# A change to a kernel

A Trainium2 kernel in raw Bass. Each change is traced through the code before it is run; then its result is given, and at the end why.

## The inputs

From the reference program:

~~~python
kernel_name = 'mk_adaln_attn_ffn_d2_seqx_r4_74af43'
~~~

The reference program's inputs, by name, type and shape:

~~~text
x: float32 [4, 512, 512]
fside_BxSxS_0: float32 [4, 512, 512]
cond_512: float32 [4, 128]
L0_cond_w: float32 [512]
L0_cond_u: float32 [512]
L0_attn_in_proj_w: float32 [2320, 512]
L0_attn_conv_w: float32 [1280, 4]
L0_attn_conv_b: float32 [1280]
L0_attn_dt_bias: float32 [16]
L0_attn_A_log: float32 [16]
L0_attn_D_skip: float32 [16]
L0_attn_norm_w: float32 [1024]
L0_attn_out_proj_w: float32 [512, 1024]
L0_cond2_w: float32 [512]
L0_cond2_u: float32 [512]
L0_ffn_gate_w: float32 [8, 512]
L0_ffn_gate_b: float32 [8]
L0_ffn_w1: float32 [8, 1024, 512]
L0_ffn_b1: float32 [8, 1024]
L0_ffn_w2: float32 [8, 512, 512]
L0_ffn_b2: float32 [8, 512]
L1_cond_w: float32 [512]
L1_cond_u: float32 [512]
L1_attn_w_q: float32 [512, 2048]
L1_attn_w_kv: float32 [512, 1024]
L1_attn_w_dense: float32 [2048, 512]
L1_cond2_w: float32 [512]
L1_cond2_u: float32 [512]
L1_ffn_gate_w: float32 [1408, 512]
L1_ffn_up_w: float32 [1408, 512]
L1_ffn_down_w: float32 [512, 1408]
L1_ffn_gate_s: float32 [1408]
L1_ffn_up_s: float32 [1408]
L1_ffn_down_s: float32 [512]
~~~

## The kernel

This version passes the check below. Parts that the changes do not touch are left out, as marked.

~~~python
from contextlib import ExitStack
import numpy as np
import concourse.bass as bass
from concourse import mybir
F32, F32R, BF16, I32 = mybir.dt.float32, mybir.dt.float32r, mybir.dt.bfloat16, mybir.dt.int32
ALU, ACT, AX = mybir.AluOpType, mybir.ActivationFunctionType, mybir.AxisListType
P = 128
BATCH, T, C = 4, 512, 512
KC = C // P
TB = T // P
N_GATES = 4
TILES = BATCH * KC
EXP30 = float(np.exp(np.float32(30.0)))
HEADS_M, HD, D_IN = 16, 64, 1024
XC = D_IN // P
N_CONV = XC + 2
IN_COLS = 2 * D_IN + 2 * P + HEADS_M
DT_COL = 2 * D_IN + 2 * P
PAIRS = HEADS_M // 2
EPS = 1e-5
E, I_MOE = 8, 512
M_PIECES, M_PIECE = 3, KC * I_MOE
# ... lines 23 to 34 left out
SCALE = DH ** -0.5
# ... lines 36 to 43 left out
COLS = {}
_at = 0
for _name, _n in (("u", 16), ("w", 16), ("conv_w", 4 * N_CONV), ("conv_b", N_CONV), ("norm_w", XC), ("d_skip", XC),
                  ("gate_s", FS), ("up_s", FS), ("down_s", KC)):
    COLS[_name] = _at
    _at += _n
N_COLS = _at
N_ROWS = 2 * HEADS_M + E
G_VEC = KC
# ... lines 53 to 63 left out
def network(nc, xT, fT, condT, cols_d, rows_d, w_in_d, w_out_d, moe_d, gw_d, bias_d, rc_d, att_d, ffn_d, outT):
    g_dram = nc.dram_tensor("gates", (N_GATES * TILES, P, T), F32, kind="Internal").ap()
    u_dram = nc.dram_tensor("u_tok", (TOKENS, C), F32, kind="Internal").ap()
    y_dram = nc.dram_tensor("y_slot", (NBLK * P, C), F32, kind="Internal").ap()
# ... lines 68 to 70 left out
    with ctx:
        def sem(name):
            return ctx.enter_context(nc.semaphore(name))
        def sb(name, shape, dt=F32, stack=ctx):
            return stack.enter_context(nc.sbuf_tensor(name, shape, dt))
        XT = sb("XT", [P, KC, BATCH * T])
        cols = sb("cols", [P, N_COLS])
        rows = sb("rows", [P, N_ROWS])
        u_all = sb("u_all", [P, N_GATES * TILES])
        decay = sb("decay", [P, N_GATES * TILES])
        oscale = sb("oscale", [P, N_GATES * TILES])
# ... lines 82 to 85 left out
        ident_b = sb("ident_b", [P, P], BF16)
        ones = sb("ones", [P, P])
        sel_h = sb("sel_h", [P, HEADS_M], F32R)
# ... lines 89 to 98 left out
        def col(name, i):
            return cols[:, COLS[name] + i:COLS[name] + i + 1]
# ... lines 101 to 109 left out
        with ExitStack() as s:
            w_out = sb("w_out", [P, XC, C], F32, s)
            um = sb("um", [P, KC, T], F32, s)
            xa = sb("xa", [P, XC, T], F32, s)
            xdt = sb("xdt", [P, TB, D_IN], F32, s)
            state = sb("state", [P, TB - 1, D_IN], F32, s)
            w_in = sb("w_in", [P, KC, IN_COLS], F32, s)
            tri = sb("tri", [P, P], F32, s)
            neg4 = sb("neg4", [P, TB, P], BF16, s)
            sel_p = sb("sel_p", [P, PAIRS, P], F32R, s)
            bT = sb("bT", [P, T], F32, s)
            cT = sb("cT", [P, T], F32, s)
            b_tok = sb("b_tok", [P, TB, P], F32, s)
            cb = sb("cb", [P, TB, P], F32, s)
# ... lines 124 to 131 stand in the diff
                sb(f"dt{i}", [P, NB], F32, s) for i in range(13))
# ... lines 133 to 140 stand in the diff
            m_stage = sb("m_stage", [P, MOE_W], F32, s)
            mw = sb("mw", [P, 2, 2, MOE_W], F32R, s)
            ug = sb("ug", [P, 3, C], F32, s)
# ... lines 144 to 223 left out
        g_clamped, ob_read = sem("g_clamped"), sem("ob_read")
        g_exp, g_vec, g_pool, pre_in = sem("g_exp"), sem("g_vec"), sem("g_pool"), sem("pre_in")
        gm_fetched, x_tanh, u_ready = sem("gm_fetched"), sem("x_tanh"), sem("u_ready")
        g_fetched = [sem(f"g_fetched{b}") for b in range(BATCH)]
# ... lines 228 to 239 stand in the diff
        out_done, x_added = sem("out_done"), sem("x_added")
        lgt_done, lgt_copied, lgt_used, ut_T = sem("lgt_done"), sem("lgt_copied"), sem("lgt_used"), sem("ut_T")
        ut_copied = [sem(f"ut_copied{i}") for i in range(2)]
# ... lines 243 to 269 left out
            sem("f_down"), sem("fx_acc"))
        stored = sem("stored")
        FIRST, FIRST_DMA = 1, 16
# ... lines 273 to 278 stand in the diff
        S_, TT_, PP = bank[0:3], bank[3:5], bank[5:8]
        FG, FU, FD = bank[0:2], bank[2:4], bank[4:8]
        S_AT = [(2, 256, 256), (2, 0, 256), (1, 0, 384), (0, 0, 512)]
# ... lines 282 to 291 left out
            def inc(self, ins):
                ins.then_inc(self.s, 1)
                self.n += 1
            def wait(self):
                self.eng.wait_ge(self.s, self.base + self.n)
        CONV_ORDER = [XC, XC + 1] + list(range(XC))
        Q_BANK, C_BANK, D_BANK, KV_BANK = [1, 0, 1, 1], [0, 2, 2, 2], [2, 0, 1, 2], 0
# ... lines 299 to 306 stand in the diff
                sp.wait_ge(s, count - per * (BATCH - 1 - b))
                sp.dma_start(o_view[:, :, b * T:(b + 1) * T], XT[:, :, b * T:(b + 1) * T]).then_inc(stored, 16)
                n += 16
# ... lines 310 to 318 left out
        def g_store(eng, k, s):
            eng.wait_ge(g_pool, k * P_PAIR + P_PAIR)
            dst = g_dram[bass.ds(k * 2 + G_VEC, 2)].rearrange("o p t -> p o t")
            eng.dma_start(dst, g_values(s)).then_inc(g_out[min(s, LATE)], 16)
        def gate_sums(eng, st, d, o, v, ek, eu, e, f):
            d_t = d.to_broadcast([P, T])
            combined, scan = eng.scalar_tensor_tensor, eng.tensor_tensor_scan
            st.inc(combined(ek, ek, EXP30, ek, ALU.min, ALU.min))
            st.wait()
            st.inc(combined(e, ek, 1.0, v, ALU.mult, ALU.mult))
            st.inc(scan(f, d_t, ek, 0.0, ALU.mult, ALU.add))
            st.wait()
            st.inc(combined(v, eu, EXP30, v, ALU.min, ALU.mult))
            st.inc(scan(ek[:, ::-1], d_t, ek[:, ::-1], 0.0, ALU.mult, ALU.add))
            st.wait()
            st.inc(combined(ek[:, 1:T], f[:, 0:T - 1], d, ek[:, 1:T], ALU.mult, ALU.add))
            st.wait()
            st.inc(scan(f, d_t, e, 0.0, ALU.mult, ALU.add))
            st.inc(combined(eu, eu, EXP30, ek, ALU.min, ALU.add))
            st.wait()
            st.inc(scan(e[:, ::-1], d_t, e[:, ::-1], 0.0, ALU.mult, ALU.add))
            st.inc(eng.tensor_scalar(eu, eu, 1e-8, o, ALU.max, ALU.mult))
            st.wait()
            st.inc(combined(e[:, 1:T], f[:, 0:T - 1], d, e[:, 1:T], ALU.mult, ALU.add))
            st.wait()
            st.inc(combined(v, v, 1.0, e, ALU.mult, ALU.add))
# ... lines 345 to 354 left out
        def gate_exps(eng, k, s, t):
# ... lines 356 to 363 left out
            A(ek, v, ACT.Exp).then_inc(g_exp, 1)
            A(eu, v, ACT.Exp, bias=u_all[:, bass.ds(k * 2 + (G_VEC + t), 1)]).then_inc(g_exp, 1)
# ... lines 366 to 370 left out
        def gate_forward(eng, k, s, t, i):
# ... lines 372 to 374 left out
            d = decay[:, bass.ds(k * 2 + (G_VEC + t), 1)].to_broadcast([P, T])
# ... lines 376 to 380 left out
        def gate_backward(eng, k, s, t, i):
# ... lines 382 to 384 left out
            d = decay[:, bass.ds(k * 2 + (G_VEC + t), 1)].to_broadcast([P, T])
# ... lines 386 to 392 left out
        def gate_dens(eng, k, s):
            for t in range(2):
                _, e, _, eu = g_tile(s, t)
                eng.wait_ge(g_pool, k * P_PAIR + P_ADDED[t])
                nc.vector.tensor_scalar(e, eu, 1e-8, oscale[:, bass.ds(k * 2 + (G_VEC + t), 1)], ALU.max, ALU.mult).then_inc(g_vec, 1)
        def gate_inverse(eng, k, s, half=None):
            r = g_tile(s, 1)[2]
            eng.wait_ge(g_pool, k * P_PAIR + P_DENS)
            if half is None:
                nc.vector.reciprocal(r, r).then_inc(g_vec, 2)
            else:
                o = slice(half * (T // 2), (half + 1) * (T // 2))
                nc.vector.reciprocal(r[:, o], r[:, o]).then_inc(g_vec, 1)
# ... lines 406 to 448 left out
        def mamba_pair(b, r):
            return b * G_MAMBA + (1 + r), (1 + r) % 2
# ... lines 451 to 454 left out
        pre_v, pre_ek = ([pre_buf(i + o) for i in range(KC)] for o in (0, KC))
        pre_eu = [state[:, i // 2, (i % 2) * T:(i % 2 + 1) * T] for i in range(KC)]
        block = ctx.enter_context(nc.Block())
        @block.sync
        def _(sp):
            for counted in (*g_out, gm_fetched):
                sp.sem_inc(counted, FIRST_DMA)
            sp.dma_start(cols[:], cols_d).then_inc(loaded, 16)
# ... lines 463 to 465 left out
            for i in range(KC):
                sp.dma_start(pre_v[i], fT[i]).then_inc(pre_in, 16)
# ... lines 468 to 471 left out
            def gates(b, last):
# ... lines 473 to 480 left out
                sp.wait_ge(z_done, FIRST + PAIRS * (b + 1))
# ... lines 482 to 487 left out
            def fetch_gate(layer, b, dst, fetched):
# ... lines 489 to 497 left out
                sp.dma_start(dst, src).then_inc(fetched, 16)
# ... lines 499 to 561 left out
        def _(pool):
# ... lines 563 to 627 left out
            def gather_out(a):
                if a >= TB:
                    pool.wait_ge(cb_T, a - 3 if a < TB + 2 else a - 1)
                dst = og2 if 2 <= a < TB else og
                for k in range(2):
                    nc.gpsimd.indirect_dma_start(
                        dst[:, a % 2, k, :], None, y_dram,
# ... lines 635 to 665 left out
        def _(act):
# ... lines 667 to 673 left out
            A(dec0[:], cols[:, COLS["w"]:COLS["w"] + 16], ACT.Exp).then_inc(setup_act, 1)
            act.wait_ge(setup_act, 1)
            A(dec0[:], dec0[:], ACT.Exp, scale=-1.0).then_inc(setup_act, 1)
            A(a_neg[:], rows[:, HEADS_M:2 * HEADS_M], ACT.Exp).then_inc(setup_act, 1)
            act.wait_ge(setup_mm, 1)
            A(tf[:], bank[0][:, 0:BATCH], ACT.Tanh, scale=0.5).then_inc(setup_act, 1)
            def gate(pair, t):
                gate_exps(act, *pair, t)
            act.wait_ge(setup_step, SETUP_STEPS)
# ... lines 683 to 685 left out
            for i in range(KC):
                A(pre_ek[i], pre_v[i], ACT.Exp).then_inc(setup_act, 1)
                A(pre_eu[i], pre_v[i], ACT.Exp, bias=u_all[:, i:i + 1]).then_inc(setup_act, 1)
                if i < 2:
                    gate((0, 0), i)
            def tanh_x(k, b, dst, reused):
                if reused is not None:
                    act.wait_ge(u_ready, FIRST + reused)
                A(dst, XT[:, :, tok(b)], ACT.Tanh, scale=0.5).then_inc(x_tanh, 1)
            act.wait_ge(pre_in, 16 * KC + 16)
            for j in range(XC):
                A(w_out[:, j, :], w_out[:, j, :], ACT.Copy, scale=col("norm_w", j)).then_inc(setup_act, 1)
# ... lines 698 to 739 stand in the diff
                        act.wait_ge(ssq_done, PAIRS * b + j - 1)
                    A(sq[:, j % 2, :], xa[:, j, :], ACT.Square).then_inc(sq_done, 1)
# ... lines 742 to 769 stand in the diff
                    act.wait_ge(x_added, KC * (BATCH - 1))
                    for nxt in range(BATCH - 1):
                        tanh_x(BATCH + nxt, nxt, tx_moe, BATCH + nxt)
# ... lines 773 to 777 left out
            A(ex[:], lg[:], ACT.Exp).then_inc(lg_exp, 1)
            def up_tanh(j, q):
# ... lines 780 to 782 left out
                A(m_t[:], UG[q][:], ACT.Tanh, scale=0.851).then_inc(m_tanh, 1)
# ... lines 784 to 786 left out
            def split_hi(e, slot):
                for p in range(M_PIECES):
# ... lines 789 to 791 left out
                    dst = mw[:, slot, 0, o] if isinstance(slot, int) else mw[:, bass.ds(slot, 1), 0, o].rearrange("p o w -> p (o w)")
                    A(dst, m_stage[:, o], ACT.Copy).then_inc(mw_hi_ready, 1)
            def block_act(pair, h, q, flags, last):
# ... lines 795 to 807 left out
                if (h, q) == (1, 2):
                    gate((k + 1, s), 0)
                    gate((k + 1, s), 1)
# ... lines 811 to 813 left out
                A(m_o[:, o, :], DN[:], ACT.Copy, scale=0.5).then_inc(out_copied, 1)
# ... lines 815 to 819 left out
                dst = y_dram[j * P:(j + 1) * P, :] if last else y_dram[bass.ds(j * P, P), :]
                act.dma_start(dst, m_o[:, o, :]).then_inc(y_stored[o], 16)
# ... lines 822 to 824 left out
            gate(moe_pair(0), 0)
            gate(moe_pair(0), 1)
# ... lines 827 to 837 left out
            def gated_input(b, ffn=False):
# ... lines 839 to 843 left out
                A(u_in[:, :, tok(b % BATCH)], XT[:, :, tok(b % BATCH)], ACT.Tanh, scale=0.5).then_inc(x_tanh, 1)
                act.wait_ge(u_ready, FIRST + k + 1)
# ... lines 846 to 865 left out
            def probs_exp(i, h):
# ... lines 867 to 869 left out
                for qb in range(TB):
                    bk, c0, _ = S_AT[qb]
                    w = (qb + 1) * P
                    A(probs[:, h % 2, PR_AT[qb]:PR_AT[qb] + w], S_[bk][:, c0:c0 + w], ACT.Exp,
                      bias=nmx[:, h % 2, qb:qb + 1], scale=SCALE,
# ... lines 875 to 892 left out
            def att_act(i, mod, u=None):
# ... lines 894 to 903 left out
                if half == 0:
                    gate((k, ATT), 0)
                    gate((k, ATT), 1)
# ... lines 907 to 955 left out
            def ffn_y(s, b):
# ... lines 957 to 961 left out
                A(f_t[:], FG[b % 2][:], ACT.Tanh, scale=f_sc[:, 0:1]).then_inc(f_tanh, 1)
                A(f_u[:], FU[b % 2][:], ACT.Copy, scale=f_sc[:, 1:2]).then_inc(f_lin, 1)
# ... lines 964 to 968 left out
            def ffn_act(it, par, last):
                s = it * 2 + par
                for b in range(BATCH):
                    if b < BATCH - 1:
                        ffn_y(s, b + 1)
                    elif not last:
# ... lines 975 to 982 left out
        def _(dve):
            dve.sem_inc(ob_read, KC)
            for counted in (u_ready, fw_split, f_split, pt_split, ax_acc, f_yready, fx_acc):
                dve.sem_inc(counted, FIRST)
            V = nc.vector
            setup = Steps(dve, setup_step)
            dve.wait_ge(loaded, 64)
            def spread(name, i):
                return cols[:, COLS[name] + 4 * i:COLS[name] + 4 * i + 4].unsqueeze(1).to_broadcast([P, BATCH, KC])
            def gate_cols(t_, i):
                return t_[:, TILES * i:TILES * (i + 1)].rearrange("p (b c) -> p b c", b=BATCH)
# ... lines 994 to 1001 stand in the diff
            setup.inc(V.tensor_scalar(a_neg[:], a_neg[:], -1.0, None, ALU.mult))
            setup.inc(V.tensor_scalar(fac[:], tf[:], 0.25, 0.75, ALU.mult, ALU.add))
            setup.inc(V.tensor_scalar(osc[:], tf[:], 0.05, 0.45, ALU.mult, ALU.add))
            setup.wait()
            setup.inc(V.reciprocal(osc[:], osc[:]))
            setup.wait()
            for i in range(N_GATES):
                d0 = dec0[:, 4 * i:4 * i + 4].unsqueeze(1).to_broadcast([P, BATCH, KC])
                setup.inc(V.tensor_tensor(gate_cols(decay, i), d0, fac[:].unsqueeze(2).to_broadcast([P, BATCH, KC]), ALU.mult))
                setup.inc(V.tensor_copy(gate_cols(oscale, i), osc[:].unsqueeze(2).to_broadcast([P, BATCH, KC])))
            setup.wait()
            setup.inc(V.tensor_scalar(decay[:], decay[:], DECAY_MAX, None, ALU.min))
            setup.wait()
            assert setup.n == SETUP_STEPS
            setup.inc(V.tensor_scalar(edge[:], decay[:], 1.0, None, ALU.add))
            setup.inc(V.tensor_scalar(inflow[:], decay[:], -1.0, 1.0, ALU.mult, ALU.add))
            setup.wait()
            setup.inc(V.tensor_tensor(inflow[:], inflow[:], edge[:], ALU.mult))
            setup.wait()
            setup.inc(V.reciprocal(edge[:], inflow[:]))
            setup.wait()
            dve.wait_ge(masks_ready, N_MASKS)
            def clamp(pair, t):
                gate_clamp(dve, *pair, t)
            def scans(pair, t):
                gate_scans(dve, *pair, t)
            def dens(pair):
                gate_dens(dve, *pair)
            def inverse(pair):
# ... lines 1031 to 1037 stand in the diff
                setup.inc(V.tensor_tensor(um[:, i, :], pre_v[i], pre_ek[i], ALU.mult))
                if i == 0:
                    clamp((0, 0), 0)
                elif i == 1:
                    scans((0, 0), 0)
                    clamp((0, 0), 1)
                elif i == 2:
                    scans((0, 0), 1)
                else:
                    dens((0, 0))
            setup.wait()
            def gated(k, u, tx, fetched, n):
                dve.wait_ge(x_tanh, k + 1)
                dve.wait_ge(fetched, 16 * n)
                V.scalar_tensor_tensor(u, tx, 1.0, u, ALU.add, ALU.mult).then_inc(u_ready, 1)
            step = Steps(dve, dve_step)
            def mamba_input(b):
                gated(b, um[:].rearrange("p k t -> p (k t)"), txm.rearrange("p k t -> p (k t)"), gm_fetched, b + 1)
            def moe_input(b):
                gated(BATCH + b, uf1[:, b].rearrange("p k t -> p (k t)"), tx_moe.rearrange("p k t -> p (k t)"), g_fetched[b], 1)
            mamba_input(0)
# ... lines 1059 to 1064 stand in the diff
                    return t_[:].rearrange("p (a h) -> p a h", a=TB)
                step.inc(V.tensor_tensor(th(d_x), SM[:, 0:NB].rearrange("p (a h) -> p a h", a=TB), dtb, ALU.add))
                step.wait()
                V.scalar_tensor_tensor(d_a[:], d_x[:], -1.0, d_x[:], ALU.mult, ALU.max).then_inc(dt_abs, 1)
                dve.wait_ge(dt_exp, b + 1)
                step.inc(V.tensor_scalar(d_s[:], d_e[:], 2.0, None, ALU.add))
                step.wait()
                step.inc(V.reciprocal(d_p[:], d_s[:]))
                step.wait()
                step.inc(V.tensor_tensor(d_s[:], d_e[:], d_p[:], ALU.mult))
                step.wait()
                step.inc(V.tensor_tensor(d_q[:], d_s[:], d_s[:], ALU.mult))
                step.wait()
                step.inc(V.tensor_scalar(d_p[:], d_q[:], 1.0 / 17, None, ALU.mult))
                for i in range(7, 0, -1):
                    step.wait()
                    step.inc(V.scalar_tensor_tensor(d_p[:], d_p[:], 1.0 / (2 * i + 1), d_q[:], ALU.add, ALU.mult))
                step.wait()
                step.inc(V.scalar_tensor_tensor(d_p[:], d_p[:], 1.0, d_s[:], ALU.add, ALU.mult))
                step.inc(V.tensor_scalar(d_x[:], d_x[:], 0.0, None, ALU.max))
                step.wait()
                step.inc(V.scalar_tensor_tensor(dt_t[:], d_p[:], 2.0, d_x[:], ALU.mult, ALU.add))
# ... lines 1087 to 1092 stand in the diff
                        if k > 1:
                            step.wait()
                        ins = V.scalar_tensor_tensor(acc[q % 2][:, k:T], PJ[q % 2][:, 0:T - k], col("conv_w", 4 * ch + 3 - k),
                                                     acc[q % 2][:, k:T], ALU.mult, ALU.add)
                        if k < 3:
# ... lines 1098 to 1132 stand in the diff
                    return t_[:, h0:h0 + 8].unsqueeze(2).to_broadcast([P, 8, HD])
                def state_sum(tb):
                    dve.wait_ge(s_done, (TB - 1) * b + tb + 1)
                    for half in range(2):
                        o = slice(half * 512, half * 512 + 512)
                        if tb:
                            if half == 0:
                                dve.wait_ge(state_done, (TB - 1) * b + tb)
                            step.inc(V.tensor_tensor(state[:, tb, o].rearrange("p (h d) -> p h d", h=8),
                                                     state[:, tb - 1, o].rearrange("p (h d) -> p h d", h=8),
                                                     per_head(cdec, tb, half), ALU.mult))
                            step.wait()
                            ins = V.tensor_tensor(state[:, tb, o], state[:, tb, o], PJ[half][:], ALU.add)
                        else:
                            ins = V.tensor_copy(state[:, tb, o], PJ[half][:])
                        if half:
                            ins.then_inc(state_done, 1)
                        else:
                            step.inc(ins)
                for tb in range(TB):
# ... lines 1153 to 1155 left out
                    for dst, factor in ((xdt2[:, :], dts), (xdt[:, tb, :], dt_t)):
                        if factor is dts and tb == TB - 1:
                            continue
                        for half in range(2):
                            o = slice(half * 512, half * 512 + 512)
                            xt = XB[tb % 2][half][:].rearrange("p (h d) -> p h d", h=8)
                            ins = V.tensor_tensor(dst[:, o].rearrange("p (h d) -> p h d", h=8), xt,
                                                  per_head(factor, tb, half), ALU.mult)
                            if factor is dt_t and half:
                                ins.then_inc(xdt_done, 1)
                            else:
                                step.inc(ins)
# ... lines 1168 to 1224 stand in the diff
                    for nxt in range(BATCH - 1):
# ... lines 1226 to 1233 stand in the diff
                    dve.wait_ge(ob_read, KC * b + (KC + m + 1))
                    V.tensor_tensor(XT[:, m, tok(b)], XT[:, m, tok(b)], tz[:, m % 2, :], ALU.add).then_inc(x_added, 1)
                assert step.n == DVE_MAMBA, step.n
# ... lines 1237 to 1239 left out
            route.base = DVE_MAMBA * BATCH
# ... lines 1241 to 1255 left out
            gb = rows[:, 2 * HEADS_M:2 * HEADS_M + E].unsqueeze(1).to_broadcast(wide)
# ... lines 1257 to 1260 left out
            m2 = mx8[:, :, 1:2].to_broadcast(wide)
            route.inc(V.tensor_tensor(gt[:], lg[:], m2, ALU.is_gt))
            each(V.tensor_tensor(eq[:], lg[:], m2, ALU.is_equal))
            V.tensor_tensor(lg[:], lg[:], mx8[:, :, 0:1].to_broadcast(wide), ALU.subtract).then_inc(route_vec, 1)
# ... lines 1265 to 1269 left out
            each(V.tensor_tensor(pre[:], pre[:], r4[:, 0, :].unsqueeze(2).to_broadcast(wide), ALU.is_le))
# ... lines 1271 to 1280 left out
            each(V.reciprocal(r4[:, 1, :], r4[:, 0, :]))
# ... lines 1282 to 1290 left out
            each(V.tensor_tensor(cmp_, by_e[:, :, NT - 1:NT].to_broadcast([P, E, NT]),
                                 rconst("full", NT).unsqueeze(1).to_broadcast([P, E, NT]), ALU.is_gt))
# ... lines 1293 to 1298 left out
            each(V.tensor_tensor(posm[:], posm[:], nb[:, 2, :].unsqueeze(1).to_broadcast(wide), ALU.add))
# ... lines 1300 to 1305 left out
            def choices(i, n):
                return posf[:, i].rearrange("p k a -> p (k a)").unsqueeze(2).to_broadcast([P, 2 * NT, n])
# ... lines 1308 to 1310 left out
            route.inc(V.tensor_tensor(oh_r[:], choices(2, P), rconst("iota", P).unsqueeze(1).to_broadcast([P, 2 * NT, P]),
                                      ALU.is_equal))
            each(V.tensor_tensor(oh_j[:], choices(1, NBLK), rconst("iota", NBLK).unsqueeze(1).to_broadcast([P, 2 * NT, NBLK]),
                                 ALU.is_equal))
            route.inc(V.tensor_tensor(oh_v[:, :, 0, :], oh_j[:], rconst("blk", 2 * NT).unsqueeze(2).to_broadcast([P, 2 * NT, NBLK]),
                                      ALU.mult))
            V.tensor_scalar(oh_v[:, :, 1, :], oh_j[:], rconst("place", 1), None, ALU.mult).then_inc(route_vec, 1)
            each(V.tensor_tensor(ecmp[:], nb[:, 1, :].unsqueeze(1).to_broadcast([P, NBLK + 1, E]),
                                 rconst("iota", NBLK + 1).unsqueeze(2).to_broadcast([P, NBLK + 1, E]), ALU.is_le))
# ... lines 1320 to 1329 left out
            each(V.tensor_tensor(wx[:], wx[:], r4[:, 1, :].unsqueeze(2).to_broadcast(wide), ALU.mult))
# ... lines 1331 to 1415 left out
            def gated_input(b, ffn=False):
# ... lines 1417 to 1421 left out
                V.scalar_tensor_tensor(u, u, 1.0, u_g[:, :, tok(b % BATCH)], ALU.add, ALU.mult).then_inc(u_ready, 1)
# ... lines 1423 to 1443 left out
            def normalise(i, h):
                dve.wait_ge(exp_done, FIRST + TB * (HPG * i + h + 1))
                dve.wait_ge(max_ready, HPG * i + h + 1)
                V.reciprocal(rinv[:, h % 2, :], rsum[:, h % 2, :]).then_inc(r_inv, 1)
# ... lines 1448 to 1583 left out
            def ffn_add(s, b):
                for m in range(KC):
                    dve.wait_ge(f_down, FIRST + KC * (s * BATCH + b) + m + 1)
                    xm = XT[:, m, b * T:(b + 1) * T]
                    V.scalar_tensor_tensor(xm, FD[m][:], col("down_s", m), xm, ALU.mult, ALU.add).then_inc(fx_acc, 1)
# ... lines 1589 to 1598 left out
            def ffn_dve(s, par, last):
                for b in range(BATCH):
# ... lines 1601 to 1604 left out
                    elif not last:
# ... lines 1606 to 1614 left out
        def _(pe):
            for counted in (z_done, dn_done, c_done, f_down):
                pe.sem_inc(counted, FIRST)
            M = nc.tensor.matmul
            pe.wait_ge(masks_ready, N_MASKS)
            pe.wait_ge(loaded, 64)
            M(bank[0][:, 0:BATCH], ones[:], condT_s[:], start=True, stop=True).then_inc(setup_mm, 1)
            pe.wait_ge(w_loaded, 16)
            with pe.Fori(0, BATCH) as b:
                pe.wait_ge(u_ready, FIRST + b + 1)
                for tb in range(TB):
                    for k in range(KC):
                        mm = M(SM[:, tb * HEADS_M:(tb + 1) * HEADS_M], um[:, k, tb * P:(tb + 1) * P], w_in[:, k, DT_COL:IN_COLS],
                               start=(k == 0), stop=(k == KC - 1))
                mm.then_inc(dt_raw, 1)
                def project(dst, c0):
# ... lines 1631 to 1642 stand in the diff
                        M(SM[:, 128:128 + NB], ones[:], d_A[:], start=True, stop=True)
                        for tb in range(TB):
                            mm = M(EB[0:HEADS_M, tb * P:(tb + 1) * P], d_A[:, tb * HEADS_M:(tb + 1) * HEADS_M], tri[:],
# ... lines 1646 to 1656 stand in the diff
                    pe.wait_ge(bc_copied, 2 * (TB * b + tb + 1))
                    if tb:
                        pe.wait_ge(state_done, (TB - 1) * b + tb)
# ... lines 1660 to 1665 stand in the diff
                        pe.wait_ge(xdt_done, TB * b + tb - 1)
                    for ch in range(XC):
                        if tb == 0:
                            pe.wait_ge(act_ready, N_CONV * b + 2 + ch + 1)
                        mm = nc.tensor.transpose(XB[tb % 2][ch // 4][:, (ch % 4) * P:(ch % 4 + 1) * P], xa[:, ch, o], ident[:])
# ... lines 1671 to 1673 left out
                    nc.tensor.transpose(SM[:, 192:320], bT[:, o], ident[:])
                    M(SM[:, 320:448], bT[:, o], cT[:, o], start=True, stop=True).then_inc(bc_done, 1)
                    if tb == TB - 1:
                        pe.wait_ge(ct_ready, b + 1)
                        pe.wait_ge(xdt_done, TB * b + TB - 1)
# ... lines 1679 to 1699 stand in the diff
                              lm[:, j % 2, hh, tb * P:(tb + 1) * P], start=True, stop=True)
                    for tb in range(1, TB):
                        mm = M(YO[:, tb * P:(tb + 1) * P], state[:, tb - 1, j * P:(j + 1) * P], cT[:, tb * P:(tb + 1) * P],
# ... lines 1703 to 1716 stand in the diff
                            pe.wait_ge(y_done, PAIRS * b + j + 1)
                        if m == 1 and j == XC // 2:
                            pe.wait_ge(sq_done, PAIRS * (b + 1))
                            M(SM[:], ones[:], sq[:, 1, :], start=False, stop=True).then_inc(ssq_done, 1)
                        mm = M(OB[m][:], w_out[:, j, m * P:(m + 1) * P], xa[:, j, :], start=(j == 0), stop=(j == XC - 1))
# ... lines 1722 to 1725 left out
            for b in range(BATCH):
                pe.wait_ge(u_ready, FIRST + BATCH + b + 1)
                for kc in range(KC):
                    mm = M(LGT[b % 2][0:E, :], gw[:, kc, :], uf1[:, b, kc, :], start=(kc == 0), stop=(kc == KC - 1))
# ... lines 1730 to 1748 left out
            M(LGP[:, 128:256], rc[:, RC["before"]:RC["before"] + P], gt2, start=True, stop=True).then_inc(route_mm, 1)
            M(LGP[:, 256:384], ones[:], gt2, start=True, stop=True).then_inc(route_mm, 1)
            pe.wait_ge(route_vec, ONEHOT_READY)
            for c in range(2 * NT):
                mm = M(LGP[:, 0:2 * NBLK], oh_r[:, c, :], oh_v[:, c].rearrange("p v j -> p (v j)"), start=(c == 0), stop=(c == 2 * NT - 1))
            mm.then_inc(route_mm, 1)
            def product(out, x_hi, x_lo, slot, c0, q, bias):
                M(out, sel_e[:, q, :], bias_r[:, bias:bias + C], start=True, stop=False)
                for kc in range(KC):
# ... lines 1758 to 1760 left out
                    M(out, x_hi[:, kc, :], hi, start=False, stop=False)
                    M(out, x_hi[:, kc, :], lo, start=False, stop=False)
                    mm = M(out, x_lo[:, kc, :], hi, start=False, stop=(kc == KC - 1))
# ... lines 1764 to 1814 left out
            def project(dst, at, b):
                for kc in range(KC):
                    o = slice(at + kc * P, at + (kc + 1) * P)
                    mm = three(dst[:], aw_hi[:, o], aw_lo[:, o], u_hi[:, kc, tok(b)], u_lo[:, kc, tok(b)], kc == 0, kc == KC - 1)
                return mm
            def keys(i):
                pe.wait_ge(aw_split[0], i // BATCH + 1)
                project(PP[KV_BANK], A_K, i % BATCH).then_inc(k_done, 1)
            def values(i):
                pe.wait_ge(q_split, HPG * i + 2)
                project(PP[KV_BANK], A_V, i % BATCH).then_inc(v_done, 1)
            def query(i, h):
                if h == 3:
                    pe.wait_ge(aw_split[2], i // BATCH + 1)
                project(PP[Q_BANK[h]], A_Q + h * C, i % BATCH).then_inc(q_done, 1)
# ... lines 1830 to 2009 left out
def lay_out(i):
# ... lines 2011 to 2015 left out
    d_skip = np.repeat(i["L0_attn_D_skip"], HD)
    cols = np.concatenate(
# ... lines 2018 to 2022 left out
    w2 = i["L0_ffn_w2"].reshape(E, C, I_MOE // P, P).transpose(0, 3, 2, 1).reshape(E, P, M_PIECE)
# ... lines 2024 to 2028 left out
    out = dict(
# ... lines 2030 to 2035 left out
        bias=np.concatenate([b1[..., 0], b1[..., 1], i["L0_ffn_b2"]], axis=1), rc=routing_constants(), att=np.concatenate([wkv[0], wkv[1], wq, wd], axis=2), ffn=np.concatenate([up, down], axis=2))
# ... lines 2037 to 2049 left out
~~~

## The check

Each version is built for the chip and then run in the instruction-level simulator with its race detector on. The run must end, and the outputs must be finite and agree with the reference within bounds. A version can fail by a data race, a semaphore race, a deadlock, NaN or inf, wrong values, a read of memory that it has not written, or a refusal by the build. The simulator fills memory that was never written with NaN and refuses most reads of bytes that still belong to an earlier tile.

## Change 1, to the kernel above

~~~diff
--- before.py
+++ after.py
@@ -124,8 +124,8 @@
             xdt2 = sb("xdt2", [P, D_IN], F32, s)
             csT = sb("csT", [P, T], F32R, s)
             lm = sb("lm", [P, 2, 2, T], F32, s)
-            e2 = sb("e2", [P, T], F32, s)
-            tz = sb("tz", [P, 2, T], F32, s)
+            e2 = sb("e2", [P, 2, T], F32, s)
+            zs = sb("zs", [P, XC, T], F32, s)
             sq = sb("sq", [P, 2, T], F32, s)
             NB = TB * HEADS_M
             d_x, d_a, d_e, d_s, d_p, d_q, dt_t, d_A, csn, w2, w2e, dts, cdec = (
@@ -133,8 +133,8 @@
             a_neg = sb("a_neg", [P, HEADS_M], F32, s)
             eps_c = sb("eps_c", [P, 1], F32, s)
         acc = [lm[:, 0, 0, :], lm[:, 0, 1, :]]
-        cth = [e2[:, :], tz[:, 0, :]]
-        rms_inv = e2[:, :]
+        tz = lm[:, 1, :, :]
+        rms_inv = e2[:, 0, :]
         txm = lm[:, :, :, :].rearrange("p a h t -> p (a h) t")
         tx_moe = xdt[:, 0:2, :].rearrange("p a (h t) -> p (a h) t", h=2)
         with ExitStack() as s:
@@ -228,12 +228,11 @@
         u_hi_ready, u_split = sem("u_hi_ready"), sem("u_split")
         dve_step = sem("dve_step")
         dt_raw, dt_abs, dt_exp, dA_ready = sem("dt_raw"), sem("dt_abs"), sem("dt_exp"), sem("dA_ready")
-        proj_done, tap0, conv_tapped, conv_tanh, act_ready = (
-            sem("proj_done"), sem("tap0"), sem("conv_tapped"), sem("conv_tanh"), sem("act_ready"))
+        proj_done, tap0, conv_tapped, act_ready = sem("proj_done"), sem("tap0"), sem("conv_tapped"), sem("act_ready")
         cs_done, cs_neg, w_exp, ct_hi, ct_ready = sem("cs_done"), sem("cs_neg"), sem("w_exp"), sem("ct_hi"), sem("ct_ready")
         x_transposed, xdt_done, bc_done, bc_copied = sem("x_transposed"), sem("xdt_done"), sem("bc_done"), sem("bc_copied")
         s_done, state_done = sem("s_done"), sem("state_done")
-        z_done, z_tanh, zs_done = sem("z_done"), sem("z_tanh"), sem("zs_done")
+        z_done, zs_done, y_read = sem("z_done"), sem("zs_done"), sem("y_read")
         r_done, l_done, m_ready, yy_done, y_done = sem("r_done"), sem("l_done"), sem("m_ready"), sem("yy_done"), sem("y_done")
         sq_done, ssq_done, rms_done = (
             sem("sq_done"), sem("ssq_done"), sem("rms_done"))
@@ -273,6 +272,7 @@
         PJ, R0, R1, EB, YD, YO, SM = bank[0:2], bank[2], bank[3], bank[4], bank[5], bank[6], bank[7]
         OB = (*PJ, R0, R1)
         XB = (R0, R1), (YD, YO)
+        RB = (R0, R1), PJ
         LGT, UT, LGP = bank[0:2], bank[2:6], bank[6]
         UG, UL, DN, TP = bank[0:3], bank[3:6], bank[6], bank[7]
         CB = bank[4]
@@ -299,8 +299,8 @@
         T_GROUP = [(0, 512, 0), (1, 512, 512), (0, 256, 1024)]
         PT_AT = [(0, 512), (512, 384), (1024, 256), (896, 128)]
         N_MASKS = 10 + 5 + 4
-        DVE_MAMBA = 80
-        SETUP_STEPS = 20
+        DVE_MAMBA = 72
+        SETUP_STEPS = 19
         def finish(sp, s, count, per):
             n = 0
             for b in range(BATCH):
@@ -698,42 +698,44 @@
             act.wait_ge(x_loaded, 16 * BATCH)
             tanh_x(0, 0, txm, None)
             with act.Fori(0, BATCH) as b:
+                gate(mamba_pair(b, 0), 0)
                 act.wait_ge(dt_abs, b + 1)
                 A(d_e[:], d_a[:], ACT.Exp, scale=-1.0).then_inc(dt_exp, 1)
+                gate(mamba_pair(b, 0), 1)
                 def first_tap(q, ch):
                     act.wait_ge(proj_done, N_CONV * b + q + 1)
                     if q >= 2:
                         act.wait_ge(act_ready, N_CONV * b + q - 1)
                     A(acc[q % 2], PJ[q % 2][:], ACT.Identity, bias=col("conv_b", ch),
                       scale=col("conv_w", 4 * ch + 3)).then_inc(tap0, 1)
-                def conv_sig(q):
+                def conv_silu(q, ch):
                     act.wait_ge(conv_tapped, N_CONV * b + q + 1)
-                    if q >= 2:
-                        act.wait_ge(act_ready, N_CONV * b + q - 1)
-                    A(cth[q % 2], acc[q % 2], ACT.Tanh).then_inc(conv_tanh, 1)
+                    dst = xa[:, ch, :] if ch < XC else (bT, cT)[ch - XC][:]
+                    A(dst, acc[q % 2], ACT.Silu).then_inc(act_ready, 1)
+                def z_silu(j):
+                    act.wait_ge(z_done, FIRST + PAIRS * b + j + 1)
+                    A(zs[:, j, :], (R0, R1)[j % 2][:], ACT.Silu).then_inc(zs_done, 1)
                 for q, ch in enumerate(CONV_ORDER):
                     first_tap(q, ch)
-                    if q == 0:
-                        gate(mamba_pair(b, 0), 0)
-                    if q == 2:
-                        gate(mamba_pair(b, 0), 1)
-                    if q == 9:
+                    if q == 6:
+                        A(w2e[:], w2[:], ACT.Exp).then_inc(w_exp, 1)
+                        A(cdec[:], SM[:, 128:128 + NB], ACT.Exp).then_inc(w_exp, 1)
                         gate(mamba_pair(b, 1), 0)
+                        gate(mamba_pair(b, 1), 1)
+                    if q >= 2:
+                        z_silu(q - 2)
                     if q:
-                        conv_sig(q - 1)
+                        conv_silu(q - 1, CONV_ORDER[q - 1])
                     if q == 5:
                         act.wait_ge(cs_neg, b + 1)
-                        A(w2e[:], w2[:], ACT.Exp).then_inc(w_exp, 1)
-                        A(cdec[:], SM[:, 128:128 + NB], ACT.Exp).then_inc(w_exp, 1)
                         A(csT[0:HEADS_M, :], EB[0:HEADS_M, :], ACT.Copy).then_inc(ct_hi, 1)
-                conv_sig(N_CONV - 1)
+                conv_silu(N_CONV - 1, CONV_ORDER[-1])
                 for tb in range(TB):
                     act.wait_ge(bc_done, TB * b + tb + 1)
                     A(b_tok[:, tb, :], SM[:, 192:320], ACT.Copy).then_inc(bc_copied, 1)
                     A(cb[:, tb, :], SM[:, 320:448], ACT.Copy).then_inc(bc_copied, 1)
-                    if tb == 1:
-                        gate(mamba_pair(b, 1), 1)
-                act.wait_ge(act_ready, N_CONV * (b + 1))
+                    if tb >= 2:
+                        gate(mamba_pair(b, 2), tb - 2)
                 def square(j):
                     act.wait_ge(y_done, PAIRS * b + j + 1)
                     if j > 1:
@@ -742,28 +744,20 @@
                 for j in range(PAIRS):
                     act.wait_ge(r_done, PAIRS * b + j + 1)
                     if j >= 2:
-                        act.wait_ge(yy_done, PAIRS * b + j - 1)
+                        act.wait_ge(y_done, PAIRS * b + j - 1)
+                    A(e2[:, j % 2, :], EB[:], ACT.Exp).then_inc(l_done, 1)
                     for hh in range(2):
                         for tb in range(TB):
                             i = tb * HEADS_M + 2 * j + hh
-                            A(lm[:, j % 2, hh, tb * P:(tb + 1) * P], (R0, R1)[hh][:, tb * P:(tb + 1) * P], ACT.Exp,
-                              bias=csn[:, i:i + 1]).then_inc(l_done, 1)
-                    act.wait_ge(z_done, FIRST + PAIRS * b + j + 1)
-                    if j >= 2:
-                        act.wait_ge(y_done, PAIRS * b + j - 1)
-                    A(tz[:, j % 2, :], PJ[j % 2][:], ACT.Tanh, scale=0.5).then_inc(z_tanh, 1)
-                    if j:
-                        act.wait_ge(y_done, PAIRS * b + j)
-                    A(e2[:], EB[:], ACT.Exp).then_inc(l_done, 1)
-                    if j in (0, 1):
-                        gate(mamba_pair(b, 2), j)
-                    if j in (5, 7):
-                        gate(mamba_pair(b, 3), j // 7)
+                            r = RB[j % 2][hh][:, tb * P:(tb + 1) * P]
+                            A(r, r, ACT.Exp, bias=csn[:, i:i + 1]).then_inc(l_done, 1)
+                    if j in (4, 5):
+                        gate(mamba_pair(b, 3), j - 4)
                     if j:
                         square(j - 1)
                 square(PAIRS - 1)
                 act.wait_ge(ssq_done, PAIRS * (b + 1))
-                A(e2[:], SM[:], ACT.Sqrt, scale=1.0 / D_IN, bias=eps_c[:]).then_inc(rms_done, 1)
+                A(rms_inv, SM[:], ACT.Sqrt, scale=1.0 / D_IN, bias=eps_c[:]).then_inc(rms_done, 1)
                 with act.If(b < BATCH - 1):
                     tanh_x(b + 1, (b + 1) % BATCH, txm, b + 1)
                 with act.If(b == BATCH - 1):
@@ -994,8 +988,6 @@
             for i in range(N_GATES):
                 setup.inc(V.tensor_copy(gate_cols(u_all, i), spread("u", i)))
             setup.inc(V.tensor_scalar(gsh[:], cols[:, COLS["gate_s"]:COLS["gate_s"] + FS], 0.5, None, ALU.mult))
-            cw = cols[:, COLS["conv_w"]:COLS["conv_w"] + 5 * N_CONV]
-            setup.inc(V.tensor_scalar(cw, cw, 0.5, None, ALU.mult))
             setup.wait()
             setup.inc(V.tensor_tensor(ush[:], gsh[:], cols[:, COLS["up_s"]:COLS["up_s"] + FS], ALU.mult))
             dve.wait_ge(setup_act, 4)
@@ -1031,7 +1023,7 @@
                 gate_inverse(dve, *pair)
             for i in range(KC):
                 dve.wait_ge(setup_act, 4 + 2 * (i + 1))
-                gate_sums(V, setup, decay[:, i:i + 1], oscale[:, i:i + 1], pre_v[i], pre_ek[i], pre_eu[i], tz[:, 0, :], tz[:, 1, :])
+                gate_sums(V, setup, decay[:, i:i + 1], oscale[:, i:i + 1], pre_v[i], pre_ek[i], pre_eu[i], zs[:, 0, :], zs[:, 1, :])
                 setup.wait()
                 setup.inc(V.reciprocal(pre_ek[i], pre_eu[i]))
                 setup.wait()
@@ -1059,6 +1051,7 @@
             inverse((0, 0))
             with dve.Fori(0, BATCH) as b:
                 step.base = b * DVE_MAMBA
+                clamp(mamba_pair(b, 0), 0)
                 dve.wait_ge(dt_raw, b + 1)
                 dtb = rows[:, 0:HEADS_M].unsqueeze(1).to_broadcast([P, TB, HEADS_M])
                 def th(t_):
@@ -1087,6 +1080,7 @@
                 step.wait()
                 V.tensor_tensor(th(d_A), th(dt_t), a_neg[:].unsqueeze(1).to_broadcast([P, TB, HEADS_M]),
                                 ALU.mult).then_inc(dA_ready, 1)
+                clamp(mamba_pair(b, 0), 1)
                 def taps(q, ch):
                     dve.wait_ge(tap0, N_CONV * b + q + 1)
                     for k in range(1, 4):
@@ -1098,35 +1092,30 @@
                             step.inc(ins)
                         else:
                             ins.then_inc(conv_tapped, 1)
-                def conv_out(q, ch):
-                    dve.wait_ge(conv_tanh, N_CONV * b + q + 1)
-                    dst = xa[:, ch, :] if ch < XC else (bT, cT)[ch - XC][:]
-                    V.scalar_tensor_tensor(dst, cth[q % 2], 1.0, acc[q % 2], ALU.add, ALU.mult).then_inc(act_ready, 1)
                 for q, ch in enumerate(CONV_ORDER):
                     taps(q, ch)
-                    if q:
-                        conv_out(q - 1, CONV_ORDER[q - 1])
                     if q == 4:
                         dve.wait_ge(cs_done, b + 1)
                         step.inc(V.tensor_scalar(csn[:], SM[:, 64:64 + NB], -1.0, None, ALU.mult))
                         step.wait()
                         V.tensor_tensor(w2[:], SM[:, 128:128 + NB], csn[:], ALU.add).then_inc(cs_neg, 1)
-                    if q == 6:
+                    if q < 2:
+                        scans(mamba_pair(b, 0), q)
+                    elif q == 3:
+                        dens(mamba_pair(b, 0))
+                    elif q == 4:
+                        inverse(mamba_pair(b, 0))
+                    elif q == 7:
+                        clamp(mamba_pair(b, 1), 0)
+                        clamp(mamba_pair(b, 1), 1)
+                    elif q == 8:
                         dve.wait_ge(w_exp, 2 * (b + 1))
                         step.inc(V.tensor_tensor(dts[:], w2e[:], dt_t[:], ALU.mult))
                         dve.wait_ge(ct_hi, b + 1)
                         V.tensor_tensor(csT[32:32 + HEADS_M, :], EB[0:HEADS_M, :], csT[0:HEADS_M, :].bitcast(F32),
                                         ALU.subtract).then_inc(ct_ready, 1)
-                    if q == 1:
-                        clamp(mamba_pair(b, 0), 0)
-                    elif q == 3:
-                        scans(mamba_pair(b, 0), 0)
-                        clamp(mamba_pair(b, 0), 1)
-                    elif q == 5:
-                        scans(mamba_pair(b, 0), 1)
-                    elif q == 8:
-                        dens(mamba_pair(b, 0))
-                conv_out(N_CONV - 1, CONV_ORDER[-1])
+                    if q >= 8:
+                        scans(mamba_pair(b, 1), q - 8)
                 step.wait()
                 def per_head(t_, tb, half):
                     h0 = tb * HEADS_M + 8 * half
@@ -1168,57 +1157,45 @@
                     if tb:
                         state_sum(tb - 1)
                     if tb == 0:
-                        inverse(mamba_pair(b, 0))
-                        clamp(mamba_pair(b, 1), 0)
+                        dens(mamba_pair(b, 1))
                     elif tb == 1:
-                        scans(mamba_pair(b, 1), 0)
-                        clamp(mamba_pair(b, 1), 1)
-                    elif tb == 2:
-                        scans(mamba_pair(b, 1), 1)
-                    else:
-                        dens(mamba_pair(b, 1))
+                        inverse(mamba_pair(b, 1))
+                    elif tb == 3:
+                        clamp(mamba_pair(b, 2), 0)
                 def masked(j):
-                    dve.wait_ge(l_done, 9 * (PAIRS * b + j) + 8)
+                    dve.wait_ge(l_done, 9 * (PAIRS * b + j + 1))
                     for hh in range(2):
-                        V.tensor_tensor(lm[:, j % 2, hh, :], lm[:, j % 2, hh, :], cb[:].rearrange("p a l -> p (a l)"),
+                        V.tensor_tensor(lm[:, j % 2, hh, :], RB[j % 2][hh][:], cb[:].rearrange("p a l -> p (a l)"),
                                         ALU.mult).then_inc(m_ready, 1)
-                    dve.wait_ge(z_tanh, PAIRS * b + j + 1)
-                    V.scalar_tensor_tensor(tz[:, j % 2, :], tz[:, j % 2, :], 1.0, PJ[j % 2][:], ALU.add, ALU.mult).then_inc(zs_done, 1)
                 masked(0)
-                inverse(mamba_pair(b, 1))
+                clamp(mamba_pair(b, 2), 1)
+                third, fourth = mamba_pair(b, 2), mamba_pair(b, 3)
                 for j in range(PAIRS):
                     if j < PAIRS - 1:
                         masked(j + 1)
                     dve.wait_ge(yy_done, PAIRS * b + j + 1)
-                    dve.wait_ge(l_done, 9 * (PAIRS * b + j + 1))
-                    xj = xa[:, j, :]
-                    step.inc(V.scalar_tensor_tensor(xj, xj, col("d_skip", j), YD[:], ALU.mult, ALU.add))
-                    step.inc(V.tensor_tensor(e2[:, P:T], YO[:, P:T], e2[:, P:T], ALU.mult))
+                    xj, ej = xa[:, j, :], e2[:, j % 2, :]
+                    step.inc(V.tensor_tensor(ej[:, P:T], YO[:, P:T], ej[:, P:T], ALU.mult))
+                    V.scalar_tensor_tensor(xj, xj, col("d_skip", j), YD[:], ALU.mult, ALU.add).then_inc(y_read, 1)
                     step.wait()
-                    step.inc(V.tensor_tensor(xj[:, P:T], xj[:, P:T], e2[:, P:T], ALU.add))
+                    dve.wait_ge(y_read, PAIRS * b + j + 1)
+                    step.inc(V.tensor_tensor(xj[:, P:T], xj[:, P:T], ej[:, P:T], ALU.add))
                     step.wait()
-                    V.scalar_tensor_tensor(xj, xj, 0.5, tz[:, j % 2, :], ALU.mult, ALU.mult).then_inc(y_done, 1)
-                    third, fourth = mamba_pair(b, 2), mamba_pair(b, 3)
-                    if j == 0:
-                        clamp(third, 0)
-                    elif j == 1:
-                        scans(third, 0)
-                        clamp(third, 1)
+                    dve.wait_ge(zs_done, PAIRS * b + j + 1)
+                    V.tensor_tensor(xj, xj, zs[:, j, :], ALU.mult).then_inc(y_done, 1)
+                    if j < 2:
+                        scans(third, j)
                     elif j == 2:
-                        scans(third, 1)
+                        dens(third)
                     elif j == 3:
-                        dens(third)
-                    elif j == 4:
                         inverse(third)
-                    elif j == 5:
+                    elif j == 6:
                         clamp(fourth, 0)
-                    elif j == 6:
-                        scans(fourth, 0)
                         clamp(fourth, 1)
-                    else:
-                        scans(fourth, 1)
+                scans(fourth, 0)
+                scans(fourth, 1)
                 dve.wait_ge(rms_done, b + 1)
-                step.inc(V.reciprocal(rms_inv, e2[:]))
+                step.inc(V.reciprocal(rms_inv, rms_inv))
                 with dve.If(b < BATCH - 1):
                     mamba_input(b + 1)
                 with dve.If(b == BATCH - 1):
@@ -1226,8 +1203,9 @@
                         moe_input(nxt)
                 dens(fourth)
                 step.wait()
+                dve.wait_ge(u_ready, FIRST + b + 2)
                 for m in range(KC):
-                    if m == 1:
+                    if m == KC - 1:
                         inverse(fourth)
                     dve.wait_ge(out_done, KC * b + m + 1)
                     V.tensor_tensor(tz[:, m % 2, :], OB[m][:], rms_inv, ALU.mult).then_inc(ob_read, 1)
@@ -1631,12 +1609,20 @@
                     for k in range(KC):
                         mm = M(dst[:], w_in[:, k, c0:c0 + P], um[:, k, :], start=(k == 0), stop=(k == KC - 1))
                     return mm
+                def z_chunk(j):
+                    if j >= 2:
+                        pe.wait_ge(zs_done, PAIRS * b + j - 1)
+                    else:
+                        pe.wait_ge(ob_read, KC * b + (j + 3))
+                    project((R0, R1)[j % 2], j * P).then_inc(z_done, 1)
                 for q, ch in enumerate(CONV_ORDER):
                     if q >= 2:
                         pe.wait_ge(conv_tapped, N_CONV * b + q - 1)
                     else:
                         pe.wait_ge(ob_read, KC * b + (q + 1))
                     project(PJ[q % 2], D_IN + ch * P).then_inc(proj_done, 1)
+                    if 1 <= q <= PAIRS:
+                        z_chunk(q - 1)
                     if q == 3:
                         pe.wait_ge(dA_ready, b + 1)
                         M(SM[:, 64:64 + NB], tri[:], d_A[:], start=True, stop=True)
@@ -1646,11 +1632,11 @@
                                    start=True, stop=True)
                         mm.then_inc(cs_done, 1)
                 def sums(j):
+                    for hh in range(2):
+                        M(RB[j % 2][hh][:], ident_b[:], neg4[:].rearrange("p a l -> p (a l)"), start=True, stop=False)
+                        M(RB[j % 2][hh][:], sel_h[:, 2 * j + hh:2 * j + hh + 1].to_broadcast([P, P]), csT[:], start=False, stop=True)
                     if j:
-                        pe.wait_ge(l_done, 9 * (PAIRS * b + j))
-                    for hh in range(2):
-                        M((R0, R1)[hh][:], ident_b[:], neg4[:].rearrange("p a l -> p (a l)"), start=True, stop=False)
-                        M((R0, R1)[hh][:], sel_h[:, 2 * j + hh:2 * j + hh + 1].to_broadcast([P, P]), csT[:], start=False, stop=True)
+                        pe.wait_ge(l_done, 9 * (PAIRS * b + j) - 8)
                     M(EB[:], sel_p[:, j, :], csT[:], start=True, stop=True).then_inc(r_done, 1)
                 def block_state(tb):
                     pe.wait_ge(xdt_done, TB * b + tb + 1)
@@ -1660,6 +1646,7 @@
                     for half in range(2):
                         mm = M(PJ[half][:], b_tok[:, tb, :], xdt2[:, half * 512:(half + 1) * 512], start=True, stop=True)
                     mm.then_inc(s_done, 1)
+                pe.wait_ge(zs_done, PAIRS * (b + 1))
                 for tb in range(TB):
                     o = slice(tb * P, (tb + 1) * P)
                     if tb >= 2:
@@ -1679,21 +1666,14 @@
                         sums(0)
                     if tb:
                         block_state(tb - 1)
-                def z_chunk(j):
-                    if j >= 2:
-                        pe.wait_ge(zs_done, PAIRS * b + j - 1)
-                    else:
-                        pe.wait_ge(state_done, (TB - 1) * (b + 1))
-                    project(PJ[j % 2], j * P).then_inc(z_done, 1)
-                z_chunk(0)
-                z_chunk(1)
+                pe.wait_ge(state_done, (TB - 1) * (b + 1))
                 pe.wait_ge(xdt_done, TB * (b + 1))
                 sums(1)
                 pe.wait_ge(bc_copied, 2 * TB * (b + 1))
                 for j in range(PAIRS):
                     pe.wait_ge(m_ready, 2 * (PAIRS * b + j + 1))
                     if j:
-                        pe.wait_ge(y_done, PAIRS * b + j)
+                        pe.wait_ge(y_read, PAIRS * b + j)
                     for hh in range(2):
                         for tb in range(TB):
                             M(YD[hh * HD:(hh + 1) * HD, tb * P:(tb + 1) * P], xdt[:, tb, (2 * j + hh) * HD:(2 * j + hh + 1) * HD],
@@ -1703,14 +1683,11 @@
                                start=True, stop=True)
                     mm.then_inc(yy_done, 1)
                     if j < PAIRS - 2:
-                        z_chunk(j + 2)
                         sums(j + 2)
                     if j:
                         pe.wait_ge(sq_done, PAIRS * b + j)
                         M(SM[:], ones[:], sq[:, (j - 1) % 2, :], start=(j == 1), stop=False).then_inc(ssq_done, 1)
                 pe.wait_ge(setup_act, 4 + 2 * KC + XC)
-                pe.wait_ge(zs_done, PAIRS * (b + 1))
-                pe.wait_ge(l_done, 9 * PAIRS * (b + 1))
                 for m in range(KC):
                     for j in range(XC):
                         if m == 0:
~~~

### Trace

1. Hunks in order.
   - Buffers: `e2` becomes [P,2,T]; `zs` [P,8,T] is new; `tz` becomes `lm[:, 1]`; `cth` goes; `rms_inv` becomes `e2[:, 0]`.
   - Semaphores: `conv_tanh` and `z_tanh` go; `y_read` is new.
   - Banks: `RB = (R0,R1), PJ` (banks 2,3 and 0,1).
   - Constants: `DVE_MAMBA` 80 to 72, `SETUP_STEPS` 20 to 19.
   - ACT: gates move; `conv_silu` and `z_silu` use Silu; `w2e` and `cdec` move to q=6; the pair loop exponentiates in place in PSUM.
   - DVE setup: the halving of `conv_w`/`conv_b` goes; scratch is `zs[:,0:2]`.
   - DVE loop: `conv_out` goes; gate steps move; `masked` reads `RB`; the y tail uses `y_read` and `zs`; a `u_ready` wait is added.
   - PE: z chunks move into the conv loop on R0/R1; `sums` alternates banks; final waits on `zs_done` and `l_done` go.

2. Space and layout. Growth is 2048 + 16384 - 4096 = 14336 bytes per partition. The printed tensors of that scope add to about 162.9 KB, and `XT` to 32 KiB more. The gate tiles and the second scope are left out, so no total can be formed and an overlay of `uf1` cannot be placed.

3. Counts. The old pair body had three `step.inc` per j, the new one two: 8 fewer, 80 to 72. Setup loses one increment, 20 to 19. Both match.

4. Values. Formerly acc held half the convolution and gave (tanh(acc)+1)*acc = silu(2 acc). Now the weights are whole and Silu acts on acc. For z, 0.5*z*(1+tanh(z/2)) is silu(z), so dropping the final 0.5 is right. The Trainium skill's ScalarE page lists Silu and states that 4-byte PSUM writes are legal.

5. Conv and z liveness. PE at q=1 runs project(1), z_chunk(0); at q=2 project(2), z_chunk(1); at q=3 z_chunk(2), waiting for `zs_done` 8b+1. ACT gives that at q=2, after `first_tap(2)`, which needs `act_ready` 10b+1 from `conv_silu(0)` at q=1. At q=8, z_chunk(7) needs `zs_done` 8b+6, given by z_silu(5) at ACT q=7. The last, z_silu(7), runs at q=9. No cycle.

6. Bank entry. z_chunk(0) waits `ob_read` 4b+3, z_chunk(1) 4b+4; with the initial KC these are the reads of OB[2] and OB[3] in batch b-1. Before transposes take R0/R1, `pe.wait_ge(zs_done, PAIRS * (b + 1))` covers every z read.

7. `cs` chain. ACT's q=5 wait on `cs_neg` is met after DVE taps(4) and `cs_done`, which PE issues at q=3. The `w_exp` exps follow at q=6 and DVE takes them at q=8. PE next writes SM after the `zs_done` wait, hence after ACT's SM read at q=6. EB goes ACT copy, `ct_hi`, DVE subtraction, `ct_ready`, then `sums(0)`.

8. Does the SP wait on `z_done` still protect `um`? `sp.wait_ge(z_done, FIRST + PAIRS * (b + 1))` formerly followed the last projection. Now z_chunk(7) is issued at q=8 and project(9) still reads `um` and `w_in`. If a fetch into `um` depends on this wait alone, it races. Lines 473 to 480 before it and 482 to 487 after it are left out. A store of mamba_pair(b,1) before the fetch would order it: `g_store` waits `g_pool` for the whole pair, whose `inverse` is at tb=1 on DVE, after x transposes that follow project(9) on PE. Matmuls complete in program order per the TensorE page. The old placement needed pair 0's slot stored before ACT's j=0 gate for pair 2, and pair 1's before j=5, so early stores are likely but pair 1's position is not shown. Open.

9. RB trips. `sums(0)` fills banks 2,3 after `xdt_done` 4b+3, so the tb=2 readers of R0/R1 are done. `sums(1)` fills banks 0,1 after `state_done` 3(b+1), and waits `l_done` 72b+1, the first exp of j=0, for EB. ACT issues the EB exp first, so that count is exact. `sums(2)` reuses banks 2,3 after `m_ready` 16b+2, both reads of masked(0). In the last trip OB[0], OB[1] overwrite RB[1] after `m_ready` 16b+16, and OB[2], OB[3] reuse RB[0] later still. The removed `l_done` wait is implied, since masked(7) waits for 9*(8b+8).

10. Pair loop liveness, j=3. ACT waits `r_done` 8b+4 (`sums(3)` at PE trip 1) and `y_done` 8b+2, exponentiates, then square(2) waits `y_done` 8b+3. DVE trip 2 gives that after masked(3), whose `l_done` 9*(8b+4) precedes the square. PE trip 3 waits `y_read` 8b+3 from the same DVE trip. No cycle. e2 slot j%2 is rewritten after `y_done` 8b+j-1, its pair j-2 reader.

11. YO release. PE waits only `y_read`, attached to the YD reader, while the YO reader sits just before it. Is that read covered? The TensorE page gives DVE strict FIFO, and by the VectorE page a next op does not start before the earlier one's pipe drains, except a non-held one, which may start early. Completion order is not stated outright. `state_sum` attaches `state_done` only to its second half while PE relies on both, so the checker accepts that form. The dependent add itself waits both `step` and `y_read`.

12. `tz` inside `txm`. For b<3, `tz` writes follow `dve.wait_ge(u_ready, FIRST + b + 2)`, met by mamba_input(b+1), the reader of `txm`. At b=3 it is met by moe_input(0). ACT wrote `txm` after `ssq_done`, when PE's `lm` reads were over. Next batch's acc is `lm[:,0]`, released through `u_ready` and `proj_done`.

13. Remaining WARs. `xa` is rewritten by ACT after `conv_tapped`, which follows a new `proj_done` and thus all earlier PE reads. `zs` reads of b-1 are behind square(7)'s `y_done`. `rms_inv` in `e2[:,0]` is written after y_done 8(b+1), and its readers release it by `ob_read`, which z_chunk waits for. Setup's zs scratch precedes `u_ready` and hence every z_silu.

14. Gate order. Clamps 0 and 1 now both precede the scans. `g_clamped` is separate from `g_vec`; the bodies are left out. Slot 0 for pair(b,1) at ACT q=6 needs the store of pair(b-1,3), whose inverse runs at m=3 of the prior batch. Slot 1 at tb=2 needs pair(b,0), inverted at q=4. No printed cycle.

15. Weighing. The printed chains close. The riskiest moved access is project(9) reading `um` after `z_done` is complete; a data race there is the leading alternative, followed by space. The riskiest new access that closes is PE overwriting in-place PSUM, covered by `pe.wait_ge(m_ready, 2 * (PAIRS * b + j + 1))`. The forecast is a pass, with moderate confidence.

Verdict before the run: it passes the check (chance of passing: 56 in 100).

### Result

The version passed the check. It also gave the right result on a Trainium2 chip.

## Why change 1 passed

A near version failed with a data race:

~~~text
RaceCondition: Single-core race (core 0)
WRITE(lm) without proper synchronization with prior op READ(lm) which is DVE instruction #288, but this WRITE is only synchronized with DVE instructions through #287.
Prior Instruction I-4343 : DVE TensorScalarPtr wait:S[gm_fetched]>=R[DVE_tmp_4340] out=[dt.float32@um_set:[[2048, 128], [1, 2048]]] in=[dt.float32@lm_set:[[2048, 128], [1, 2048]], 1, dt.float32@um_set:[[2048, 128], [1, 2048]]] op0=AluOpType.add reverse0=False op1=AluOpType.mult reverse1=False apply_transpose=False is_tensor_scalar_addr=False is_scalar_tensor_tensor=True is_tensor_tensor_scan=False negate_second_output=False  update:S[u_ready]++1
[cut]
~~~

From that version to this one:

~~~diff
--- before.py
+++ after.py
@@ -1204,4 +1204,5 @@
                 dens(fourth)
                 step.wait()
+                dve.wait_ge(u_ready, FIRST + b + 2)
                 for m in range(KC):
                     if m == KC - 1:
~~~

The easiest break is the new alias `tz = lm[:, 1, :, :]`. `txm` is a view of all of `lm`, and DVE's `mamba_input(b + 1)` reads it just before the output loop writes `V.tensor_tensor(tz[:, m % 2, :], OB[m][:], rms_inv, ALU.mult)`. In the earlier kernel `tz` was its own tensor, so the two never met.

The read increments `u_ready`, not `dve_step`, and the last `dve_step` increment before `step.wait()` is on the reciprocal issued ahead of the read, so `step.wait()` does not cover it. The line `dve.wait_ge(u_ready, FIRST + b + 2)` does. The initial increment, `mamba_input(0)` and the loop's `mamba_input` calls give exactly 1 + (b + 2). At b = 3, where `txm` is not read, `moe_input(0)` brings the count to 6 = `FIRST` + 5.

The near version lacks only that line. Its message names the prior read I-4343, waiting on `gm_fetched`, reading `lm`, writing `um` and incrementing `u_ready`: `mamba_input`. The write to `lm` is synchronized only through DVE instruction #287, one short of #288. The message does not name the writer; likely it is the first `tz` product.

The deciding rule is the checker's, read from the message and the repair: queue order on DVE alone does not order a write after an earlier read. The Trainium skill's VectorE page states the same-engine hazard only for read-after-write.

The trace in hindsight. The forecast was right. Step 12 decided it: it names the overlap of `tz` with `txm`, the `u_ready` wait and the call that meets it for b < 3 and at b = 3, and the near version's race is that overlap without the wait. Step 4 misattributes one rule: the Trainium skill's ScalarE page lists Silu, but the rule that ScalarE may write 4-byte dtypes to PSUM stands on its PSUM page; the conclusion holds.

Recounted and agreeing: 14336 bytes of growth, 72 and 19, `l_done` 72b+1, `m_ready` 16b+2 and 16b+16, `ob_read` 4b+3 and 4b+4.

Steps 2, 8 and 14 rested on left-out lines: the space total, the fetch into `um` after `z_done`, and the gate bodies. Step 8's ordering through the store was partly a guess. The pass settles, for the checker, that the build fits, that no race on `um` was reported and that releasing `YO` by `y_read` was accepted.

To carry over. When a scratch buffer is moved onto part of another tensor, look for reads of that tensor by the same engine just before the new writes. Check that something orders the write after that read, such as a wait on a semaphore which that read, or a later compute instruction of the same engine, increments, or an explicit drain, since a wait on the engine's step counter may not cover it.
